# A change to a kernel

A Trainium2 kernel in Tile for eight cores. Each change is traced through the code before it is run; then its result is given, and at the end why.

## The inputs

From the reference program:

~~~python
kernel_name = 'mk_flamingo_gated_d1_seqx_r4_fb8cf6'
~~~

The reference program's inputs, by name, type and shape, before any split over the cores:

~~~text
x: bfloat16 [16, 256, 512]
ctx_2048: bfloat16 [16, 256, 512]
g_xattn: bfloat16 [1]
g_ffn: bfloat16 [1]
L0_xattn_ssm_kernel: bfloat16 [32, 512]
L0_xattn_D: bfloat16 [32]
L0_ffn_conv_w: bfloat16 [512, 2]
L0_ffn_Wq: bfloat16 [512, 256]
L0_ffn_Wk: bfloat16 [512, 256]
L0_ffn_Wv: bfloat16 [512, 512]
L0_ffn_Wg: bfloat16 [512, 512]
L0_ffn_router_w: bfloat16 [16, 32, 2]
L0_ffn_Wout: bfloat16 [512, 512]
~~~

## The kernel

This version passes the check below.

~~~python
import numpy as np
import concourse.bass as bass
import concourse.tile as tile
from concourse import mybir
F32 = mybir.dt.float32
I32 = mybir.dt.int32
BF16 = mybir.dt.bfloat16
F16 = mybir.dt.float16
ACT = mybir.ActivationFunctionType
ALU = mybir.AluOpType
AX = mybir.AxisListType
P = 128
L = 512
NH = 4
NB = 16
EPS = 1e-5
ORDER = (1, 2, 3, 0)
def input_shard_spec():
    core = ("core_a", "core_b", "hbm")
    return {
        "x": (None, core, None),
        "ctx_2048": (None, core, None),
        "L0_xattn_ssm_kernel": (core, None),
        "L0_xattn_D": (core,),
    }
def _consts():
    p = np.arange(P)
    b = p % NB
    j = p // NB
    eye = np.eye(P, dtype=np.float32)
    same = j[:, None] == j[None, :]
    mask = (same & (b[:, None] <= b[None, :])).astype(np.float32)
    tri = (p[::-1, None] <= p[None, :]).astype(np.float32)
    blk = p[:, None] // 32 == p[None, :] // 32
    cen = eye - blk.astype(np.float32) / 32.0
    sel = (p[:, None] // 32 == np.arange(4)[None, :]).astype(np.float32)
    inv = 1.0 / 10000.0 ** (np.arange(0, 16, 2, dtype=np.float32) / 16.0)
    ang = b[:, None].astype(np.float32) * inv[None, :]
    cos, sin = np.cos(ang), np.sin(ang)
    cc = np.concatenate([cos, cos], 1)
    ss = np.concatenate([-sin, sin], 1)
    lp1 = (b[:, None] + 1).astype(np.float32)
    return np.concatenate([eye, eye, tri, mask, cen, cc, ss, sel, -sel, lp1, eye[::-1]], 1).astype(np.float16)
C_TRI, C_MASK, C_CEN, C_CC, C_SS, C_SEL, C_LP, C_FLIP = 256, 384, 512, 640, 656, 672, 680, 681
def kernel(tc, ins, outs):
    nc = tc.nc
    x, ctx = ins["x"], ins["ctx_2048"]
    out = outs[0]
    cst = _consts()
    NC_ = cst.shape[1]
    ctab = nc.inline_tensor(cst)
    kpad = nc.dram_tensor("kpad", [1, 2 * P], BF16)
    with tc.tile_pool(name="const", bufs=1) as cp, \
            tc.tile_pool(name="work", bufs=2) as wp, \
            tc.tile_pool(name="small", bufs=3) as sp, \
            tc.tile_pool(name="psx", bufs=1, space=bass.MemoryType.PSUM) as px:
        def bank(tag, bufs, dt=F32, n=512):
            return px.tile([P, n], dt, tag=tag, bufs=bufs, name=tag)
        ctx_sb = cp.tile([P, NH, L], BF16, name="ctx_sb")
        x_sb = cp.tile([P, NH, L], BF16, name="x_sb")
        zer = cp.tile([1, P], BF16, name="zer")
        cb = cp.tile([P, NC_], F16, name="cb")
        toep = cp.tile([P, NH, L], F16, name="toep")
        toepr = cp.tile([P, NH, L], BF16, name="toepr")
        dvec = cp.tile([P, NH], BF16, name="dvec")
        gv = cp.tile([P, 2], BF16, name="gv")
        wqk = cp.tile([P, 4, 512], BF16, name="wqk")
        wv = cp.tile([P, 4, 512], BF16, name="wv")
        wg = cp.tile([P, 4, 512], BF16, name="wg")
        wo = cp.tile([P, 4, 512], BF16, name="wo")
        cw = cp.tile([P, 4, 2], BF16, name="cw")
        rwc = cp.tile([P, 4, 2], BF16, name="rwc")
        ka = ins["L0_xattn_ssm_kernel"][:, :]
        kp = kpad[:, :]
        def row_view(t, h, n=1):
            return t[:, 8 * h:8 * h + 8, :].rearrange("b j l -> j b l")
        def load_w(eng, dst, name):
            eng.dma_start(out=dst, in_=ins[name][:, :].rearrange("(t p) n -> p t n", p=P))
        def load_toep(eng, h):
            if h:
                src = bass.AP(ka.tensor, ka.offset + h * L - (P - 1), [[1, P], [1, L]])
                eng.dma_start(out=toepr[:, h, :], in_=src)
            else:
                eng.dma_start(out=toepr[:, h, P:], in_=bass.AP(ka.tensor, ka.offset + 1, [[1, P], [1, L - P]]))
                eng.dma_start(out=toepr[:, h, 0:P], in_=bass.AP(kp.tensor, kp.offset + 1, [[1, P], [1, P]]))
        h0 = ORDER[0]
        nc.sync.dma_start(out=cb[:], in_=ctab[:, :])
        nc.scalar.dma_start(out=ctx_sb[:, h0, :], in_=row_view(ctx, h0))
        load_toep(nc.sync, h0)
        nc.scalar.dma_start(out=x_sb[:, h0, :], in_=row_view(x, h0))
        nc.gpsimd.dma_start(out=gv[:, 0:1], in_=ins["g_xattn"][:].partition_broadcast(P))
        nc.gpsimd.dma_start(out=dvec[:], in_=ins["L0_xattn_D"][:].partition_broadcast(P))
        nc.gpsimd.dma_start(out=gv[:, 1:2], in_=ins["g_ffn"][:].partition_broadcast(P))
        nc.gpsimd.memset(zer[:], 0.0)
        nc.gpsimd.dma_start(out=kp[:, 0:P], in_=zer[:])
        nc.gpsimd.dma_start(out=kp[:, P:2 * P], in_=ka[0:1, 0:P])
        load_w(nc.sync, wv[:], "L0_ffn_Wv")
        nc.sync.dma_start(out=rwc[:], in_=ins["L0_ffn_router_w"][:, :, :].rearrange("(t a) d r -> (a d) t r", a=4))
        nc.sync.dma_start(out=cw[:], in_=ins["L0_ffn_conv_w"][:, :].rearrange("(t p) k -> p t k", p=P))
        for h in ORDER[1:]:
            nc.sync.dma_start(out=x_sb[:, h, :], in_=row_view(x, h))
            nc.sync.dma_start(out=ctx_sb[:, h, :], in_=row_view(ctx, h))
            load_toep(nc.sync, h)
        load_w(nc.sync, wqk[:, :, 0:256], "L0_ffn_Wq")
        load_w(nc.sync, wqk[:, :, 256:512], "L0_ffn_Wk")
        load_w(nc.sync, wg[:], "L0_ffn_Wg")
        load_w(nc.sync, wo[:], "L0_ffn_Wout")
        identb = cp.tile([P, P], BF16, name="identb")
        nc.vector.tensor_copy(identb[:], cb[:, 0:P])
        ieye = cb[:, 0:256]
        ident = cb[:, 0:128]
        tri = cb[:, C_TRI:C_TRI + P]
        maskb = cb[:, C_MASK:C_MASK + P]
        ccb = cb[:, C_CC:C_CC + 16]
        ssb = cb[:, C_SS:C_SS + 16]
        lp1 = cp.tile([P, 1], F32, name="lp1")
        nc.gpsimd.tensor_copy(lp1[:], cb[:, C_LP:C_LP + 1])
        dvf = cp.tile([P, NH], F32, name="dvf")
        nc.gpsimd.tensor_copy(dvf[:], dvec[:])
        tg = cp.tile([P, 2], F32, name="tg")
        nc.scalar.activation(tg[:], gv[:], ACT.Tanh)
        xtp = [cp.tile([P, 4, 8, 17], F16, name="xtp%d" % c) for c in range(NH)]
        for c in range(NH):
            nc.gpsimd.memset(xtp[c][:, :, :, 0:1], 0.0)
        def rsqrt(v, n):
            i = sp.tile([P, n], I32, name="nwi%d" % n)
            nc.vector.tensor_scalar(i[:], v.bitcast(I32), 1, None, ALU.logical_shift_right)
            y = sp.tile([P, n], F32, name="nwy%d" % n)
            nc.vector.tensor_scalar(y[:].bitcast(I32), i[:], -1, 0x5F3759DF, ALU.mult, ALU.add)
            a = sp.tile([P, n], F32, name="nwa%d" % n)
            for _ in range(3):
                nc.vector.tensor_tensor(a[:], y[:], y[:], ALU.mult)
                nc.vector.scalar_tensor_tensor(a[:], a[:], -0.5, v, ALU.mult, ALU.mult)
                nc.vector.scalar_tensor_tensor(y[:], a[:], 1.5, y[:], ALU.add, ALU.mult)
            return y
        qn = cp.tile([P, 4, NH, L], F16, name="qn")
        def lnx(hs):
            n = len(hs)
            mv = sp.tile([P, n, 2], F32, name="mv%d" % n)
            for i, h in enumerate(hs):
                st = sp.tile([P, 6], F32, name="st")
                nc.vector.bn_stats(st[:], x_sb[:, h, :])
                nc.vector.bn_aggr(mv[:, i, :], st[:])
            ve = sp.tile([P, n], F32, name="ve%d" % n)
            nc.vector.tensor_scalar(ve[:], mv[:, :, 1], EPS, None, ALU.add)
            rs = rsqrt(ve[:], n)
            nc.vector.tensor_scalar(rs[:], rs[:], tg[:, 0:1], None, ALU.mult)
            for i, h in enumerate(hs):
                nc.vector.tensor_scalar(qn[:, 0, h, :], x_sb[:, h, :], mv[:, i, 0:1], rs[:, i:i + 1], ALU.subtract, ALU.mult)
        def rot_pe(h):
            for d in range(1, 4):
                rp = bank("m", 4)
                nc.tensor.matmul(rp[:], ieye[:, 16 * d:16 * d + P], qn[:, 0, h, :], start=True, stop=True)
                nc.scalar.copy(qn[:, d, h, :], rp[:])
        def rot_dma(h):
            for d in range(1, 4):
                k = 16 * d
                nc.sync.dma_start(out=qn[0:P - k, d, h, :], in_=qn[k:P, 0, h, :])
                nc.sync.dma_start(out=qn[P - k:P, d, h, :], in_=qn[0:k, 0, h, :])
        def toeplitz(h, eng):
            t0 = wp.tile([P, P], F16, name="t0")
            nc.vector.tensor_tensor(t0[:], toepr[:, h, 0:P], tri, ALU.mult)
            nc.vector.scalar_tensor_tensor(toep[:, h, 0:P], cb[:, C_FLIP:C_FLIP + P], dvf[:, h:h + 1], t0[:], ALU.mult, ALU.add)
            eng(toep[:, h, P:L], toepr[:, h, P:L])
        cwf = cp.tile([P, 4, 2], F32, name="cwf")
        dg = cp.tile([P, 2, 4, P], F16, name="dg")
        def prep_conv():
            nc.gpsimd.tensor_copy(cwf[:], cw[:])
            for k in range(2):
                for t in range(4):
                    nc.gpsimd.tensor_scalar(dg[:, k, t, :], ident, cwf[:, t, k:k + 1], None, ALU.mult)
        w2 = cp.tile([P, 2, 4, 16], F16, name="w2")
        wvc = cp.tile([P, 4, 512], F16, name="wvc")
        cenb = cp.tile([P, P], BF16, name="cenb")
        rsel = cp.tile([P, 4, 2, 4], BF16, name="rsel")
        wvT = cp.tile([P, 4, 512], BF16, name="wvT")
        def prep_v():
            nc.gpsimd.tensor_copy(cenb[:], cb[:, C_CEN:C_CEN + P])
            nc.gpsimd.tensor_tensor(rsel[:], rwc[:].unsqueeze(3).to_broadcast([P, 4, 2, 4]),
                                    cb[:, C_SEL:C_SEL + 8].rearrange("p (r a) -> p r a", r=2).unsqueeze(1).to_broadcast([P, 4, 2, 4]), ALU.mult)
            for u in range(4):
                tp = bank("m", 4, BF16, 512)
                for t in range(4):
                    nc.tensor.transpose(tp[:, P * t:P * t + P], wv[:, t, P * u:P * u + P], identb[:])
                nc.scalar.copy(wvT[:, u, :], tp[:])
            yield
            w2p = bank("t", 1)
            for t in range(4):
                wp_ = bank("m", 4)
                for u in range(4):
                    lhs = wvT[:, u, P * t:P * t + P]
                    nc.tensor.matmul(wp_[:, P * u:P * u + P], lhs, cenb[:], start=True, stop=True)
                    for r in range(2):
                        nc.tensor.matmul(w2p[:, 16 * t + 4 * u:16 * t + 4 * u + 4], lhs, rsel[:, u, r, :], start=(r == 0), stop=(r == 1))
                nc.scalar.copy(wvc[:, t, :], wp_[:])
            w2v = w2p[:, 0:64].rearrange("p (t a) -> p t a", t=4)
            nc.vector.tensor_copy(w2[:, 0], w2v)
            nc.vector.tensor_tensor(w2[:, 1], w2v, w2[:, 0], ALU.subtract)
            yield
        every = cp.tile([P, NH, 8, 512], BF16, name="every")
        xs = {}
        def xattn(h):
            cr = wp.tile([P, L], BF16, name="cr")
            ca = ctx_sb[:, h, :]
            back = bass.AP(ca.tensor, ca.offset + P - 1, [list(ca.ap[0]), [P, 4], [-1, P]])
            (nc.vector if h == h0 else nc.gpsimd).tensor_copy(cr[:].rearrange("p (k c) -> p k c", k=4), back)
            if h != h0:
                yield
            tp = bank("y", 2, BF16, 1024)
            tpv = tp[:, 0:768].rearrange("p (k c) -> p k c", k=4)
            for k in range(4):
                src = cr[:, P * k:P * k + P]
                nc.tensor.transpose(tpv[:, k, 0:128], src, identb[:])
                nc.tensor.transpose(tpv[:, k, 128:192], src, identb[:, 0:64])
            cT = wp.tile([P, 4, 192], F16, name="cT")
            nc.scalar.copy(cT[:], tpv)
            kv = wp.tile([P, 5, 4, P], F16, name="kv")
            for d in range(5):
                eng = nc.gpsimd if d >= 3 and h != h0 else nc.vector
                eng.tensor_tensor(kv[:, d, :, :], cT[:, :, 0:P], cT[:, :, 16 * d:16 * d + P], ALU.mult)
            yield
            acc = bank("acc", 1)
            nc.tensor.matmul(acc[:], identb[:], x_sb[:, h, :], start=True, stop=False)
            pend = []
            def reduce(last):
                for i, (d, z) in enumerate(pend):
                    nc.tensor.matmul(acc[:], ieye[:, P - 16 * d:2 * P - 16 * d] if d else ident, z[:],
                                     start=False, stop=(last and i == len(pend) - 1))
                pend.clear()
            for d in range(5):
                y = bank("y", 2)
                for k in range(4):
                    nc.tensor.matmul(y[:, P * k:L], kv[:, d, k, :], toep[:, h, 0:L - P * k], start=(k == 0), stop=(k == 3))
                ysb = wp.tile([P, L], F16, name="ysb", bufs=3)
                nc.scalar.copy(ysb[:], y[:])
                reduce(False)
                z = wp.tile([P, L], F16, name="z", bufs=4)
                nc.vector.tensor_tensor(z[:], ysb[:], qn[:, 0, h, :], ALU.mult)
                pend.append((d, z))
                if 1 <= d <= 3:
                    z2 = wp.tile([P, L], F16, name="z2", bufs=3)
                    nc.vector.tensor_tensor(z2[:], ysb[:], qn[:, d, h, :], ALU.mult)
                    pend.append((0, z2))
                yield
            reduce(True)
            x1 = wp.tile([P, L], F16, name="x1", bufs=4)
            nc.scalar.copy(x1[:], acc[:])
            s6 = sp.tile([P, 6], F32, name="s6")
            m2 = sp.tile([P, 2], F32, name="m2")
            nc.vector.bn_stats(s6[:], acc[:])
            nc.vector.bn_aggr(m2[:], s6[:])
            v1 = sp.tile([P, 1], F32, name="v1")
            nc.vector.tensor_scalar(v1[:], m2[:, 1:2], EPS, None, ALU.add)
            r1 = rsqrt(v1[:], 1)
            nb = sp.tile([P, 1], F32, name="nb")
            nc.vector.scalar_tensor_tensor(nb[:], m2[:, 0:1], -1.0, r1[:], ALU.mult, ALU.mult)
            xn = wp.tile([P, L], F16, name="xn", bufs=4)
            nc.scalar.activation(xn[:], acc[:], ACT.Identity, bias=nb[:], scale=r1[:])
            xs[h] = (x1, xn)
            yield
        def ffn(c, cc):
            x1, xn = xs[c]
            xt = bank("t", 1, F16, 1024)
            for t in range(4):
                nc.tensor.transpose(xt[:, P * t:P * t + P], xn[:, P * t:P * t + P], ident)
            xp = xtp[c]
            nc.scalar.copy(xp[:, :, :, 1:17], xt[:, 0:512].rearrange("p (t j b) -> p t j b", t=4, j=8))
            yield
            hps = bank("m", 4)
            for t in range(4):
                sl = slice(P * t, P * t + P)
                nc.tensor.matmul(hps[:, sl], dg[:, 1, t, :], xp[:, t, :, 1:17], start=True, stop=False)
                nc.tensor.matmul(hps[:, sl], dg[:, 0, t, :], xp[:, t, :, 0:16], start=False, stop=True)
            hT = wp.tile([P, 4, P], F16, name="hT")
            nc.scalar.activation(hT[:].rearrange("p t n -> p (t n)"), hps[:], ACT.Silu)
            yield
            dps = bank("m", 4)
            for t in range(4):
                for e in range(2):
                    nc.tensor.matmul(dps[:, 0:16], hT[:, t, :], w2[:, e, t, :], start=(t == 0 and e == 0), stop=(t == 3 and e == 1))
            qkps = bank("m", 4)
            for t in range(4):
                nc.tensor.matmul(qkps[:], hT[:, t, :], wqk[:, t, :], start=(t == 0), stop=(t == 3))
            sgn = sp.tile([P, 16], F16, name="sgn")
            nc.vector.tensor_scalar(sgn[:], dps[:, 0:16], 0.0, 2.0, ALU.is_ge, ALU.mult)
            nc.vector.tensor_scalar(sgn[:], sgn[:], -1.0, None, ALU.add)
            th = sp.tile([P, 16], F32, name="th")
            nc.scalar.activation(th[:], dps[:, 0:16], ACT.Tanh, scale=0.5)
            qk = wp.tile([P, 512], F16, name="qk")
            nc.scalar.activation(qk[:, 0:256], qkps[:, 0:256], ACT.Silu)
            nc.scalar.copy(qk[:, 256:512], qkps[:, 256:512])
            yield
            nc.tensor.matmul(dps[:, 32:48], maskb, sgn[:], start=True, stop=True)
            gps = bank("m", 4)
            for t in range(4):
                nc.tensor.matmul(gps[:], hT[:, t, :], wg[:, t, :], start=(t == 0), stop=(t == 3))
            m1 = wp.tile([P, 512], F16, name="m1")
            mm2 = wp.tile([P, 512], F16, name="mm2")
            nc.gpsimd.tensor_tensor(m1[:].rearrange("p (h f) -> p h f", f=16),
                                    qk[:].rearrange("p (h f) -> p h f", f=16),
                                    ccb.unsqueeze(1).to_broadcast([P, 32, 16]), ALU.mult)
            q4 = qk[:].rearrange("p (h s f) -> p h s f", s=2, f=8)
            m4 = mm2[:].rearrange("p (h s f) -> p h s f", s=2, f=8)
            nc.vector.tensor_tensor(m4[:, :, 0, :], q4[:, :, 1, :], ssb[:, 0:8].unsqueeze(1).to_broadcast([P, 32, 8]), ALU.mult)
            nc.vector.tensor_tensor(m4[:, :, 1, :], q4[:, :, 0, :], ssb[:, 8:16].unsqueeze(1).to_broadcast([P, 32, 8]), ALU.mult)
            nsc = sp.tile([P, 16], F32, name="nsc")
            nc.vector.tensor_tensor(nsc[:], dps[:, 32:48], sgn[:], ALU.mult)
            qk2 = wp.tile([P, 32, 2, 16], F16, name="qk2")
            nc.vector.tensor_tensor(qk2[:, :, 0, :], m1[:].rearrange("p (h f) -> p h f", f=16),
                                    mm2[:].rearrange("p (h f) -> p h f", f=16), ALU.add)
            for i in range(2):
                nc.vector.tensor_tensor(qk2[:, 16 * i:16 * i + 16, 1, :], qk2[:, 16 * i:16 * i + 16, 0, :],
                                        sgn[:].unsqueeze(2).to_broadcast([P, 16, 16]), ALU.mult)
            gsb = wp.tile([P, 512], F16, name="gsb")
            nc.scalar.activation(gsb[:], gps[:], ACT.Silu)
            yield
            vps = bank("m", 4)
            for t in range(4):
                nc.tensor.matmul(vps[:], hT[:, t, :], wvc[:, t, :], start=(t == 0), stop=(t == 3))
            vsb = wp.tile([P, 512], F16, name="vsb")
            nc.scalar.copy(vsb[:], vps[:])
            qkf = qk2[:].rearrange("p h s f -> p (h s f)")
            qkT = wp.tile([P, 2, 4, P], F16, name="qkT")
            tq = bank("t", 1, F16, 1024)
            for i in range(2):
                for g in range(4):
                    nc.tensor.transpose(tq[:, 512 * i + P * g:512 * i + P * g + P], qkf[:, 512 * i + P * g:512 * i + P * g + P], ident)
            nc.scalar.copy(qkT[:].rearrange("p i g n -> p (i g n)"), tq[:])
            nc.vector.tensor_tensor(th[:], th[:], sgn[:], ALU.mult)
            nc.vector.tensor_scalar(th[:], th[:], 1.0, None, ALU.add)
            rt = sp.tile([P, 16], F32, name="rt")
            nc.vector.reciprocal(rt[:], th[:])
            wgt = sp.tile([P, 16], F32, name="wgt")
            nc.vector.scalar_tensor_tensor(wgt[:], nsc[:], lp1[:], rt[:], ALU.add, ALU.mult)
            ep2 = sp.tile([P, 16], F32, name="ep2")
            nc.vector.scalar_tensor_tensor(ep2[:], wgt[:], 64.0 * EPS, wgt[:], ALU.mult, ALU.mult)
            yield
            ss = wp.tile([P, 4, 4, P], BF16, name="ss")
            for r0 in (0, 2):
                spb = [bank("m", 4) for r in range(2)]
                for g in range(4):
                    for i in range(2):
                        r = r0 + i
                        nc.tensor.matmul(spb[i][:, P * g:P * g + P], qkT[32 * r:32 * r + 32, 1, g, :],
                                         qkT[32 * r:32 * r + 32, 0, g, :], start=True, stop=True)
                for i in range(2):
                    nc.vector.tensor_tensor(ss[:, r0 + i, :, :], spb[i][:].rearrange("p (g n) -> p g n", g=4),
                                            maskb.unsqueeze(1).to_broadcast([P, 4, P]), ALU.mult)
                yield
            ops = bank("m", 4)
            for r in range(4):
                for g in range(4):
                    hd = 4 * g + r
                    nc.tensor.matmul(ops[:, 32 * hd:32 * hd + 32], ss[:, r, g, :], vsb[:, 32 * hd:32 * hd + 32], start=True, stop=True)
            sq = wp.tile([P, 512], F32, name="sq")
            nc.scalar.activation(sq[:], ops[:], ACT.Square)
            og = wp.tile([P, 512], F32, name="og")
            nc.vector.tensor_tensor(og[:], ops[:], gsb[:], ALU.mult)
            vr = sp.tile([P, 16], F32, name="vr")
            nc.vector.tensor_reduce(vr[:], sq[:].rearrange("p (h d) -> p h d", d=32), AX.X, ALU.add)
            nc.vector.scalar_tensor_tensor(vr[:], vr[:], 1.0 / 32.0, ep2[:], ALU.mult, ALU.add)
            ro = rsqrt(vr[:], 16)
            nc.vector.tensor_scalar(ro[:], ro[:], tg[:, 1:2], None, ALU.mult)
            go = wp.tile([P, 512], F16, name="go")
            nc.vector.tensor_tensor(go[:].rearrange("p (h d) -> p h d", d=32), og[:].rearrange("p (h d) -> p h d", d=32),
                                    ro[:].unsqueeze(2).to_broadcast([P, 16, 32]), ALU.mult)
            yield
            gt = bank("t", 1, F16, 1024)
            for t in range(4):
                nc.tensor.transpose(gt[:, P * t:P * t + P], go[:, P * t:P * t + P], ident)
            goT = wp.tile([P, 4, P], F16, name="goT")
            nc.scalar.copy(goT[:].rearrange("p t n -> p (t n)"), gt[:, 0:512])
            yield
            fps = bank("m", 4)
            nc.tensor.matmul(fps[:], ident, x1[:], start=True, stop=False)
            for t in range(4):
                nc.tensor.matmul(fps[:], goT[:, t, :], wo[:, t, :], start=False, stop=(t == 3))
            mine = wp.tile([P, 512], BF16, name="mine")
            nc.scalar.copy(mine[:], fps[:])
            ev = every[:, c, :, :]
            recv = cc.sems[ORDER.index(c)]
            inc = cc.remote_dma_broadcast_einops(ev, mine[:], remote_sem=recv, repeat="R p f -> S p R f")
            cc.wait_inc(recv, inc, acquire=[ev])
            for r in range(8):
                nc.sync.dma_start(out=row_view(out, 4 * r + c), in_=every[:, c, r, :])
            yield
        with tc.collective(replica_groups=[list(range(8))], shared_outs=[every[:]], sems=NH) as cc:
            gens = {("x", h): xattn(h) for h in ORDER}
            pv = prep_v()
            toeplitz(h0, nc.vector.tensor_copy)
            next(gens[("x", h0)])
            lnx([h0])
            next(gens[("x", h0)])
            rot_pe(h0)
            next(pv)
            next(gens[("x", h0)])
            prep_conv()
            next(pv)
            X, G = 10.0, 2.0
            DX, DF = 1.4, (0.0, 1.0, 2.2, 3.8, 6.0, 8.5, 9.5, 11.5, 14.5, 16.0)
            ev = []
            def extra(i):
                def f():
                    h = ORDER[i]
                    lnx([h])
                    rot_dma(h)
                    toeplitz(h, nc.gpsimd.tensor_copy)
                return f
            for i, h in enumerate(ORDER):
                for k in range(7):
                    if i or k > 2:
                        ev.append((i * X + k * DX, 0, ("x", h)))
                if i:
                    ev.append((i * X - 2.5, 0, ("x", h)))
                for k in range(10):
                    ev.append((i * X + 7 * DX + 0.8 + DF[k], 1, ("f", h)))
                if i:
                    ev.append((i * X - 6.0, -1, extra(i)))
            ev.sort(key=lambda e: e[:2])
            for _, _, key in ev:
                if callable(key):
                    key()
                    continue
                if key not in gens:
                    gens[key] = ffn(key[1], cc)
                next(gens[key])
~~~

## The check

Each version is built for the chip and then run in the instruction-level simulator with its race detector on. The run must end, and the outputs must be finite and agree with the reference within bounds. A version can fail by a data race, a semaphore race, a deadlock, NaN or inf, wrong values, a read of memory that it has not written, or a refusal by the build. The simulator fills memory that was never written with NaN and refuses most reads of bytes that still belong to an earlier tile. Tile gives a tile its slot at its first write; tiles of one tag take their slots in the order in which the code first writes them, while other ready work may be reordered; a deadlock over slots is found when the kernel is built.

## Change 1, to the kernel above

~~~diff
--- before.py
+++ after.py
@@ -1,3 +1,4 @@
+import ml_dtypes
 import numpy as np
 import concourse.bass as bass
 import concourse.tile as tile
@@ -30,6 +31,7 @@
     eye = np.eye(P, dtype=np.float32)
     same = j[:, None] == j[None, :]
     mask = (same & (b[:, None] <= b[None, :])).astype(np.float32)
+    mask64 = np.concatenate([mask[:64, :64], mask[64:, 64:]], 0)
     tri = (p[::-1, None] <= p[None, :]).astype(np.float32)
     blk = p[:, None] // 32 == p[None, :] // 32
     cen = eye - blk.astype(np.float32) / 32.0
@@ -40,8 +42,8 @@
     cc = np.concatenate([cos, cos], 1)
     ss = np.concatenate([-sin, sin], 1)
     lp1 = (b[:, None] + 1).astype(np.float32)
-    return np.concatenate([eye, eye, tri, mask, cen, cc, ss, sel, -sel, lp1, eye[::-1]], 1).astype(np.float16)
-C_TRI, C_MASK, C_CEN, C_CC, C_SS, C_SEL, C_LP, C_FLIP = 256, 384, 512, 640, 656, 672, 680, 681
+    return np.concatenate([eye, eye, tri, mask, cen, cc, ss, sel, -sel, lp1, eye[::-1], mask64], 1).astype(np.float16)
+C_TRI, C_MASK, C_CEN, C_CC, C_SS, C_SEL, C_LP, C_FLIP, C_M64 = 256, 384, 512, 640, 656, 672, 680, 681, 809
 def kernel(tc, ins, outs):
     nc = tc.nc
     x, ctx = ins["x"], ins["ctx_2048"]
@@ -49,6 +51,7 @@
     cst = _consts()
     NC_ = cst.shape[1]
     ctab = nc.inline_tensor(cst)
+    itab = nc.inline_tensor(np.eye(P, dtype=np.float32).astype(ml_dtypes.bfloat16))
     kpad = nc.dram_tensor("kpad", [1, 2 * P], BF16)
     with tc.tile_pool(name="const", bufs=1) as cp, \
             tc.tile_pool(name="work", bufs=2) as wp, \
@@ -84,51 +87,62 @@
                 eng.dma_start(out=toepr[:, h, P:], in_=bass.AP(ka.tensor, ka.offset + 1, [[1, P], [1, L - P]]))
                 eng.dma_start(out=toepr[:, h, 0:P], in_=bass.AP(kp.tensor, kp.offset + 1, [[1, P], [1, P]]))
         h0 = ORDER[0]
-        nc.sync.dma_start(out=cb[:], in_=ctab[:, :])
+        identb = cp.tile([P, P], BF16, name="identb")
         nc.scalar.dma_start(out=ctx_sb[:, h0, :], in_=row_view(ctx, h0))
+        nc.sync.dma_start(out=identb[:], in_=itab[:, :])
         load_toep(nc.sync, h0)
         nc.scalar.dma_start(out=x_sb[:, h0, :], in_=row_view(x, h0))
+        nc.sync.dma_start(out=cb[:], in_=ctab[:, :])
+        nc.gpsimd.dma_start(out=dvec[:], in_=ins["L0_xattn_D"][:].partition_broadcast(P))
         nc.gpsimd.dma_start(out=gv[:, 0:1], in_=ins["g_xattn"][:].partition_broadcast(P))
-        nc.gpsimd.dma_start(out=dvec[:], in_=ins["L0_xattn_D"][:].partition_broadcast(P))
         nc.gpsimd.dma_start(out=gv[:, 1:2], in_=ins["g_ffn"][:].partition_broadcast(P))
         nc.gpsimd.memset(zer[:], 0.0)
         nc.gpsimd.dma_start(out=kp[:, 0:P], in_=zer[:])
         nc.gpsimd.dma_start(out=kp[:, P:2 * P], in_=ka[0:1, 0:P])
         load_w(nc.sync, wv[:], "L0_ffn_Wv")
+        h = ORDER[1]
+        nc.sync.dma_start(out=ctx_sb[:, h, :], in_=row_view(ctx, h))
+        nc.sync.dma_start(out=x_sb[:, h, :], in_=row_view(x, h))
+        load_toep(nc.sync, h)
         nc.sync.dma_start(out=rwc[:], in_=ins["L0_ffn_router_w"][:, :, :].rearrange("(t a) d r -> (a d) t r", a=4))
         nc.sync.dma_start(out=cw[:], in_=ins["L0_ffn_conv_w"][:, :].rearrange("(t p) k -> p t k", p=P))
-        for h in ORDER[1:]:
-            nc.sync.dma_start(out=x_sb[:, h, :], in_=row_view(x, h))
-            nc.sync.dma_start(out=ctx_sb[:, h, :], in_=row_view(ctx, h))
-            load_toep(nc.sync, h)
         load_w(nc.sync, wqk[:, :, 0:256], "L0_ffn_Wq")
         load_w(nc.sync, wqk[:, :, 256:512], "L0_ffn_Wk")
         load_w(nc.sync, wg[:], "L0_ffn_Wg")
+        for h in ORDER[2:]:
+            nc.sync.dma_start(out=ctx_sb[:, h, :], in_=row_view(ctx, h))
+            nc.sync.dma_start(out=x_sb[:, h, :], in_=row_view(x, h))
+            load_toep(nc.sync, h)
         load_w(nc.sync, wo[:], "L0_ffn_Wout")
-        identb = cp.tile([P, P], BF16, name="identb")
-        nc.vector.tensor_copy(identb[:], cb[:, 0:P])
         ieye = cb[:, 0:256]
         ident = cb[:, 0:128]
         tri = cb[:, C_TRI:C_TRI + P]
         maskb = cb[:, C_MASK:C_MASK + P]
+        mask64 = cb[:, C_M64:C_M64 + 64]
+        mhalf = cp.tile([P, 16], F32, name="mhalf")
+        nc.gpsimd.memset(mhalf[:], -0.5)
         ccb = cb[:, C_CC:C_CC + 16]
         ssb = cb[:, C_SS:C_SS + 16]
         lp1 = cp.tile([P, 1], F32, name="lp1")
         nc.gpsimd.tensor_copy(lp1[:], cb[:, C_LP:C_LP + 1])
         dvf = cp.tile([P, NH], F32, name="dvf")
-        nc.gpsimd.tensor_copy(dvf[:], dvec[:])
+        nc.vector.tensor_copy(dvf[:], dvec[:])
         tg = cp.tile([P, 2], F32, name="tg")
         nc.scalar.activation(tg[:], gv[:], ACT.Tanh)
         xtp = [cp.tile([P, 4, 8, 17], F16, name="xtp%d" % c) for c in range(NH)]
         for c in range(NH):
             nc.gpsimd.memset(xtp[c][:, :, :, 0:1], 0.0)
-        def rsqrt(v, n):
+        def rsqrt(v, n, pool=False):
+            if pool:
+                y = sp.tile([P, n], F32, name="nwp%d" % n)
+                nc.gpsimd.tensor_tensor(y[:], v, mhalf[:, 0:n], ALU.pow)
+                return y
             i = sp.tile([P, n], I32, name="nwi%d" % n)
             nc.vector.tensor_scalar(i[:], v.bitcast(I32), 1, None, ALU.logical_shift_right)
             y = sp.tile([P, n], F32, name="nwy%d" % n)
             nc.vector.tensor_scalar(y[:].bitcast(I32), i[:], -1, 0x5F3759DF, ALU.mult, ALU.add)
             a = sp.tile([P, n], F32, name="nwa%d" % n)
-            for _ in range(3):
+            for _ in range(2):
                 nc.vector.tensor_tensor(a[:], y[:], y[:], ALU.mult)
                 nc.vector.scalar_tensor_tensor(a[:], a[:], -0.5, v, ALU.mult, ALU.mult)
                 nc.vector.scalar_tensor_tensor(y[:], a[:], 1.5, y[:], ALU.add, ALU.mult)
@@ -143,7 +157,7 @@
                 nc.vector.bn_aggr(mv[:, i, :], st[:])
             ve = sp.tile([P, n], F32, name="ve%d" % n)
             nc.vector.tensor_scalar(ve[:], mv[:, :, 1], EPS, None, ALU.add)
-            rs = rsqrt(ve[:], n)
+            rs = rsqrt(ve[:], n, hs[0] != h0)
             nc.vector.tensor_scalar(rs[:], rs[:], tg[:, 0:1], None, ALU.mult)
             for i, h in enumerate(hs):
                 nc.vector.tensor_scalar(qn[:, 0, h, :], x_sb[:, h, :], mv[:, i, 0:1], rs[:, i:i + 1], ALU.subtract, ALU.mult)
@@ -183,7 +197,7 @@
                 for t in range(4):
                     nc.tensor.transpose(tp[:, P * t:P * t + P], wv[:, t, P * u:P * u + P], identb[:])
                 nc.scalar.copy(wvT[:, u, :], tp[:])
-            yield
+                yield
             w2p = bank("t", 1)
             for t in range(4):
                 wp_ = bank("m", 4)
@@ -193,11 +207,14 @@
                     for r in range(2):
                         nc.tensor.matmul(w2p[:, 16 * t + 4 * u:16 * t + 4 * u + 4], lhs, rsel[:, u, r, :], start=(r == 0), stop=(r == 1))
                 nc.scalar.copy(wvc[:, t, :], wp_[:])
+                if t < 3:
+                    yield
             w2v = w2p[:, 0:64].rearrange("p (t a) -> p t a", t=4)
             nc.vector.tensor_copy(w2[:, 0], w2v)
             nc.vector.tensor_tensor(w2[:, 1], w2v, w2[:, 0], ALU.subtract)
             yield
-        every = cp.tile([P, NH, 8, 512], BF16, name="every")
+        every = {c: [cp.tile([P, 8, w], BF16, name="every%d_%d" % (c, i)) for i in range(512 // w)]
+                 for c in ORDER for w in (256 if c == ORDER[-1] else 512,)}
         xs = {}
         def xattn(h):
             cr = wp.tile([P, L], BF16, name="cr")
@@ -251,7 +268,7 @@
             nc.vector.bn_aggr(m2[:], s6[:])
             v1 = sp.tile([P, 1], F32, name="v1")
             nc.vector.tensor_scalar(v1[:], m2[:, 1:2], EPS, None, ALU.add)
-            r1 = rsqrt(v1[:], 1)
+            r1 = rsqrt(v1[:], 1, True)
             nb = sp.tile([P, 1], F32, name="nb")
             nc.vector.scalar_tensor_tensor(nb[:], m2[:, 0:1], -1.0, r1[:], ALU.mult, ALU.mult)
             xn = wp.tile([P, L], F16, name="xn", bufs=4)
@@ -326,41 +343,49 @@
                 for g in range(4):
                     nc.tensor.transpose(tq[:, 512 * i + P * g:512 * i + P * g + P], qkf[:, 512 * i + P * g:512 * i + P * g + P], ident)
             nc.scalar.copy(qkT[:].rearrange("p i g n -> p (i g n)"), tq[:])
-            nc.vector.tensor_tensor(th[:], th[:], sgn[:], ALU.mult)
-            nc.vector.tensor_scalar(th[:], th[:], 1.0, None, ALU.add)
-            rt = sp.tile([P, 16], F32, name="rt")
-            nc.vector.reciprocal(rt[:], th[:])
-            wgt = sp.tile([P, 16], F32, name="wgt")
-            nc.vector.scalar_tensor_tensor(wgt[:], nsc[:], lp1[:], rt[:], ALU.add, ALU.mult)
-            ep2 = sp.tile([P, 16], F32, name="ep2")
-            nc.vector.scalar_tensor_tensor(ep2[:], wgt[:], 64.0 * EPS, wgt[:], ALU.mult, ALU.mult)
-            yield
-            ss = wp.tile([P, 4, 4, P], BF16, name="ss")
+            ta = sp.tile([P, 16], F32, name="ta")
+            nc.gpsimd.tensor_tensor(ta[:], th[:], sgn[:], ALU.mult)
+            nc.gpsimd.tensor_scalar(ta[:], ta[:], 1.0, None, ALU.add)
+            ta2 = sp.tile([P, 16], F32, name="ta2")
+            nc.gpsimd.tensor_tensor(ta2[:], ta[:], ta[:], ALU.mult)
+            tat = sp.tile([P, 16], F32, name="tat")
+            nc.gpsimd.tensor_scalar(tat[:], ta[:], tg[:, 1:2], None, ALU.mult)
+            tb = sp.tile([P, 16], F32, name="tb")
+            nc.gpsimd.tensor_scalar(tb[:], nsc[:], lp1[:], 8.0 * EPS ** 0.5, ALU.add, ALU.mult)
+            tb2 = sp.tile([P, 16], F32, name="tb2")
+            nc.gpsimd.tensor_tensor(tb2[:], tb[:], tb[:], ALU.mult)
+            yield
+            ss = wp.tile([P, 4, 4, 64], BF16, name="ss")
             for r0 in (0, 2):
                 spb = [bank("m", 4) for r in range(2)]
                 for g in range(4):
-                    for i in range(2):
-                        r = r0 + i
-                        nc.tensor.matmul(spb[i][:, P * g:P * g + P], qkT[32 * r:32 * r + 32, 1, g, :],
-                                         qkT[32 * r:32 * r + 32, 0, g, :], start=True, stop=True)
+                    for a in range(2):
+                        for i in range(2):
+                            r = r0 + i
+                            sl = slice(64 * a, 64 * a + 64)
+                            nc.tensor.matmul(spb[i][sl, 64 * g:64 * g + 64], qkT[32 * r:32 * r + 32, 1, g, sl],
+                                             qkT[32 * r:32 * r + 32, 0, g, sl], start=True, stop=True)
                 for i in range(2):
-                    nc.vector.tensor_tensor(ss[:, r0 + i, :, :], spb[i][:].rearrange("p (g n) -> p g n", g=4),
-                                            maskb.unsqueeze(1).to_broadcast([P, 4, P]), ALU.mult)
+                    nc.vector.tensor_tensor(ss[:, r0 + i, :, :], spb[i][:, 0:256].rearrange("p (g n) -> p g n", g=4),
+                                            mask64.unsqueeze(1).to_broadcast([P, 4, 64]), ALU.mult)
                 yield
             ops = bank("m", 4)
             for r in range(4):
                 for g in range(4):
                     hd = 4 * g + r
-                    nc.tensor.matmul(ops[:, 32 * hd:32 * hd + 32], ss[:, r, g, :], vsb[:, 32 * hd:32 * hd + 32], start=True, stop=True)
+                    for a in range(2):
+                        sl = slice(64 * a, 64 * a + 64)
+                        nc.tensor.matmul(ops[sl, 32 * hd:32 * hd + 32], ss[sl, r, g, :], vsb[sl, 32 * hd:32 * hd + 32], start=True, stop=True)
             sq = wp.tile([P, 512], F32, name="sq")
             nc.scalar.activation(sq[:], ops[:], ACT.Square)
             og = wp.tile([P, 512], F32, name="og")
             nc.vector.tensor_tensor(og[:], ops[:], gsb[:], ALU.mult)
             vr = sp.tile([P, 16], F32, name="vr")
             nc.vector.tensor_reduce(vr[:], sq[:].rearrange("p (h d) -> p h d", d=32), AX.X, ALU.add)
-            nc.vector.scalar_tensor_tensor(vr[:], vr[:], 1.0 / 32.0, ep2[:], ALU.mult, ALU.add)
-            ro = rsqrt(vr[:], 16)
-            nc.vector.tensor_scalar(ro[:], ro[:], tg[:, 1:2], None, ALU.mult)
+            nc.vector.scalar_tensor_tensor(vr[:], vr[:], 1.0 / 32.0, ta2[:], ALU.mult, ALU.mult)
+            nc.vector.tensor_tensor(vr[:], vr[:], tb2[:], ALU.add)
+            ro = rsqrt(vr[:], 16, c != ORDER[-1])
+            nc.vector.tensor_tensor(ro[:], ro[:], tat[:], ALU.mult)
             go = wp.tile([P, 512], F16, name="go")
             nc.vector.tensor_tensor(go[:].rearrange("p (h d) -> p h d", d=32), og[:].rearrange("p (h d) -> p h d", d=32),
                                     ro[:].unsqueeze(2).to_broadcast([P, 16, 32]), ALU.mult)
@@ -376,29 +401,29 @@
             for t in range(4):
                 nc.tensor.matmul(fps[:], goT[:, t, :], wo[:, t, :], start=False, stop=(t == 3))
             mine = wp.tile([P, 512], BF16, name="mine")
-            nc.scalar.copy(mine[:], fps[:])
-            ev = every[:, c, :, :]
-            recv = cc.sems[ORDER.index(c)]
-            inc = cc.remote_dma_broadcast_einops(ev, mine[:], remote_sem=recv, repeat="R p f -> S p R f")
-            cc.wait_inc(recv, inc, acquire=[ev])
-            for r in range(8):
-                nc.sync.dma_start(out=row_view(out, 4 * r + c), in_=every[:, c, r, :])
-            yield
-        with tc.collective(replica_groups=[list(range(8))], shared_outs=[every[:]], sems=NH) as cc:
+            w = 256 if c == ORDER[-1] else 512
+            for i in range(512 // w):
+                sl = slice(i * w, i * w + w)
+                nc.scalar.copy(mine[:, sl], fps[:, sl])
+                ev = every[c][i]
+                recv = cc.sems[ORDER.index(c) + i]
+                inc = cc.remote_dma_broadcast_einops(ev[:], mine[:, sl], remote_sem=recv, repeat="R p f -> S p R f")
+                cc.wait_inc(recv, inc, acquire=[ev[:]])
+                for r in range(8):
+                    nc.sync.dma_start(out=row_view(out, 4 * r + c)[:, :, sl], in_=ev[:, r, :])
+            yield
+        with tc.collective(replica_groups=[list(range(8))], shared_outs=[e[:] for c in ORDER for e in every[c]], sems=NH + 1) as cc:
             gens = {("x", h): xattn(h) for h in ORDER}
             pv = prep_v()
+            next(gens[("x", h0)])
             toeplitz(h0, nc.vector.tensor_copy)
             next(gens[("x", h0)])
             lnx([h0])
-            next(gens[("x", h0)])
             rot_pe(h0)
-            next(pv)
-            next(gens[("x", h0)])
             prep_conv()
-            next(pv)
-            X, G = 10.0, 2.0
-            DX, DF = 1.4, (0.0, 1.0, 2.2, 3.8, 6.0, 8.5, 9.5, 11.5, 14.5, 16.0)
-            ev = []
+            X = 12.0
+            DX, DF = 1.5, (0.0, 1.2, 2.4, 4.2, 6.4, 8.4, 9.4, 11.0, 14.6, 16.0)
+            ev = [(1.5 + 1.4 * k, 2, "prep_v") for k in range(8)]
             def extra(i):
                 def f():
                     h = ORDER[i]
@@ -408,7 +433,7 @@
                 return f
             for i, h in enumerate(ORDER):
                 for k in range(7):
-                    if i or k > 2:
+                    if i or k > 1:
                         ev.append((i * X + k * DX, 0, ("x", h)))
                 if i:
                     ev.append((i * X - 2.5, 0, ("x", h)))
@@ -421,6 +446,9 @@
                 if callable(key):
                     key()
                     continue
+                if key == "prep_v":
+                    next(pv)
+                    continue
                 if key not in gens:
                     gens[key] = ffn(key[1], cc)
                 next(gens[key])
~~~

### Trace

1. The diff, hunk by hunk.
   - `_consts` gains `mask64`, appended at column 809, with `C_M64`. `itab` is a second inline tensor, bf16.
   - Loads: `identb` arrives by DMA instead of a vector copy. `cb`, `dvec` and the per-head loads are reordered. `mhalf` is new, and `dvf` moves to VectorE.
   - `rsqrt` gains a GpSimd `ALU.pow` path (tag `nwp%d`). The Newton path drops from 3 rounds to 2.
   - `lnx`, `r1` and `ro` choose between the two paths.
   - `prep_v` gets more yields.
   - `every` becomes a dict of tiles, two of 256 columns for head 0.
   - The gate arithmetic moves to `ta`, `ta2`, `tat`, `tb`, `tb2` on GpSimd.
   - `ss`, `spb` and `ops` work in 64-row blocks.
   - The broadcast loops over `i`, with `sems=NH + 1`.
   - The start-up sequence and the event times are rearranged.

2. Constant table. The widths before `mask64` are 256+128+128+128+16+16+4+4+1+128 = 809, so `C_M64` = 809 is right. The mask is nonzero only inside blocks of 16 rows, so its two diagonal 64×64 blocks hold everything. Closed.

3. Loads. `kp` is written by two GpSimd DMAs, and its reader is `load_toep` with h = 0. `ORDER[2:]` = (3, 0), so head 0 still comes after both writes in the code. Heads 1 (`h0`), 2 (`ORDER[1]`), 3 and 0 each get x, ctx and toep once. `identb` is written by DMA ahead of its first transpose, and `cb` ahead of `toeplitz`. Closed.

4. Gate algebra. Before, `wgt = (nsc+lp1)/ta` and `ep2 = 64 EPS wgt^2`. Now the argument is `vr/32*ta2 + tb2`, which is ta² times the old one. Its inverse root is therefore the old one divided by ta, and `tat = ta*tg` restores the factor. The GpSimd operands `th`, `sgn`, `nsc`, `lp1` and `tg` are all in SBUF, so the Trainium skill's PSUM page (GpSimd cannot touch PSUM) is respected. On whether GpSimd accepts `ALU.pow` in a tensor_tensor, the Trainium skill does not say. Two Newton rounds leave an error of some 5e-6, which is small beside the f16 data.

5. 64-blocks. `spb[i][sl, 64*g:64*g+64]` contracts 32 rows at 32r. Bank `spb[i]` serves one r only, so row tiles do not share a bank there. a = 0 fills partitions 0-63 and a = 1 fills 64-127, for columns 0-255. The read `spb[i][:, 0:256]` covers exactly what was written.
   In `ops`, row tile 0 writes partitions 0-63 and row tile 64 writes 64-127 of one bank. Can they collide? The Trainium skill (PSUM) measures the collision of row tiles on one bank × quadrant, and these quadrants differ. It also quotes the vendor's broader statement that different row tiles may not access one bank at the same time. A residual doubt stays.

6. Broadcast. `(256 if c == ORDER[-1] else 512,)` is a one-element tuple. Head 0 gives i = 0, 1 with semaphores 3 and 4 out of 5; the others use 0, 1 and 2. The two halves of `mine` are disjoint, and `row_view(...)[:, :, sl]` is [8, 16, 256] against `ev[:, r, :]` of [128, 256]. The tile names are distinct. Closed.

7. `prep_v` trips. There are 4 yields for u, 3 for t and 1 final: 8, against 8 events. `w2p` holds the only slot of tag `t` from event k = 4 to k = 7. Can `ffn`'s `xt`, also tag `t`, come in between? The last event is at 1.5 + 1.4*7 and the first ffn event at 10.5 + 0.8. Both are nominally 11.3, and a tie would put ffn first (1 < 2). In doubles 1.4*7 rounds to 9.799999999999999, so the sum is 11.299999999999999, below 11.3. `prep_v` finishes first, by one rounding step. `w2` is read at 13.7. Closed.

8. Start-up of `xattn(h0)`, h0 = 1. With `if h != h0: yield` skipped, the first `next` runs `cr`, the transposes, `cT` and `kv`, up to the yield after `kv`. It reads only ctx and `identb`.
   The second `next` runs `acc`, then d = 0: the `y` matmuls, `ysb`, `reduce(False)`, and
   `nc.vector.tensor_tensor(z[:], ysb[:], qn[:, 0, h, :], ALU.mult)`, then yields.
   New order: `next`, `toeplitz(h0, ...)`, `next`, `lnx([h0])`, `rot_pe(h0)`.
   `toep[:, 1]` is written before the second `next`, so that read is fine. Who writes `qn[:, 0, 1, :]`? Only the last line of `lnx`: `nc.vector.tensor_scalar(qn[:, 0, h, :], x_sb[:, h, :], ...)`. It is called after the second `next`.

9. Does anything earlier write those bytes? `rot_pe` and `rot_dma` write d = 1..3 only, and both come after `lnx` of their head. No memset touches `qn`. In the old order, `toeplitz`, `next`, `lnx`, `next`, the `lnx` write stood between the first and second `next`. The diff adds one `next` at the front and removes the one after `lnx`, so the d = 0 trip moves ahead of the write.
   Dependencies follow the order in which the code records accesses. The `z` read is recorded first, so the later `lnx` write is ordered behind it as write-after-read. No reordering can bring the write forward. The read is of a tile that has had no write at all.

10. Count check: 2 calls before the events plus k = 2..6 make 7, equal to the 7 yields of `xattn(h0)`. So the generator does not run out. The fault is only in where `lnx` sits relative to the second call. Other heads: `extra(i)` at i*X - 6 runs `lnx` before their first `next` at i*X - 2.5, so they are sound.

11. Weighing. The certain fault is the d = 0 product of head 1 reading `qn[:, 0, 1, :]` before `lnx([h0])` writes it, on every schedule and every core. The bytes were never written. If that read were let through, the NaN would travel through `z` into `acc`, but the unwritten read is met first. The tile also has no slot at that point, so the build might stop on it in another form; that is less likely as the reported class. The `pow` operand and the shared `ops` bank are only possible faults. The forecast is a failure by a read of unwritten memory.

Verdict before the run: it reads memory that it has not written, or goes out of bounds (chance of passing: 4 in 100).

### Result

The version read memory that it had not written, or went out of bounds.

~~~text
concourse.bass_interp.WorkerFailure: Worker process crashed during simulation: 1 (exit code 1), 2 (exit code 1), 3 (exit code 1), 4 (exit code 1), 5 (exit code 1), 6 (exit code 1), 7 (exit code 1), 8 (exit code 1)
Worker 1 raised RuntimeError: Attempt to read data for sbuf tensor qn_167 (id: 29) accessed memory that's uninitialized
(The other workers' errors are in this exception's `raised`, and on stderr.)
~~~

## Trying a fix

Steps 8 and 9 found this fault. The `qn_167` that worker 1 names is the tile `qn`; its unwritten block is `qn[:, 0, 1, :]`. The repair here puts `lnx([h0])` ahead of the second `next`, which keeps the early first `next` and all trip counts.

~~~diff
--- before.py
+++ after.py
@@ -418,6 +418,6 @@
             next(gens[("x", h0)])
             toeplitz(h0, nc.vector.tensor_copy)
+            lnx([h0])
             next(gens[("x", h0)])
-            lnx([h0])
             rot_pe(h0)
             prep_conv()
~~~

The d = 0 product then follows the write of `qn[:, 0, 1, :]`, and `rot_pe(h0)` still precedes the d = 1 trip at event time 3.0. The generator keeps its 2 + 5 calls, and no tile or bank is added. What remains is what the first fault may have hidden: `ALU.pow` on GpSimd, the 64-row blocks sharing the `ops` bank, and the split broadcast of head 0. The algebra and counts of these hold on paper, so a pass is likely. Chance of passing: 83 in 100.

The patched version passed the check.

The run confirms that the read of `qn` is gone and that the `ALU.pow` operand, the 64-row blocks and the split broadcast get through the check; the patched version was not run on a chip. No run tested those hunks alone. The patch cures the fault. It gives up only the recorded place of the d = 0 trip ahead of `lnx([h0])`. Placing `lnx([h0])` before the first `next` would also serve.

## Why change 1 failed

The deciding rule is the check's, stated with it: no read of memory that the version has not written. Recorded order fixes which access comes first, so scheduling could not supply the value. Before the change, `lnx([h0])` stood between the first and second calls of the generator and protected the product. On a chip, by the code, head `h0`'s product would use whatever bytes SBUF held (not run).

The trace in hindsight. The forecast made before the first run was right. Steps 8 and 9 decided it and hold: no other line writes those bytes ahead of the read.

Recounted: 809 columns ahead of `mask64`, 8 yields of `prep_v`, 2 + 5 = 7 yields of `xattn(h0)`, semaphores 0 to 4 of 5. Two steps are loose. Step 1 lists `r1` among the calls that choose a path, while `rsqrt(v1[:], 1, True)` always takes the GpSimd one. Step 9 leaves out that the diff also removes the `next(gens[("x", h0)])` after `next(pv)`, which is why step 10 counts two calls.

Steps 4 and 5 left open the `ALU.pow` operand on GpSimd and the two row tiles in the `ops` bank. The patched version keeps both, so the check accepts them; neither was run on a chip.

To carry over. When the driver calls of a generator are reordered, list what each call reads up to its next yield, and check that the code which writes each of those tiles, wherever it is called, still comes before the call that reads it.
